# A change to a kernel

A Trainium2 kernel in raw Bass. Each change is traced through the code before it is run; then its result is given, and at the end why.

## The inputs

From the reference program:

~~~python
kernel_name = 'mk_perceiver_d2_seqx_r4_3cf217'
~~~

The reference program's inputs, by name, type and shape:

~~~text
x: float32 [128, 32, 256]
ctx_1024: float32 [128, 257, 256]
mask_BxSxS2_ik1: int32 [128, 32, 257]
L0_xattn_Wq: float32 [256, 256]
L0_xattn_bq: float32 [256]
L0_xattn_Wk: float32 [256, 256]
L0_xattn_bk: float32 [256]
L0_xattn_Wv: float32 [256, 256]
L0_xattn_bv: float32 [256]
L0_xattn_Wo: float32 [256, 256]
L0_xattn_bo: float32 [256]
L0_attn_W_in: float32 [512, 256]
L0_attn_conv_w: float32 [256, 3]
L0_attn_W_x: float32 [96, 256]
L0_attn_W_dt: float32 [256, 64]
L0_attn_b_dt: float32 [256]
L0_attn_A_log: float32 [256, 16]
L0_attn_D_param: float32 [256]
L0_attn_W_C: float32 [256, 16]
L0_attn_W_out: float32 [256, 256]
L0_ffn_w1: float32 [1024, 256]
L0_ffn_b1: float32 [1024]
L0_ffn_w2: float32 [256, 1024]
L0_ffn_b2: float32 [256]
L1_xattn_Wq: float32 [256, 256]
L1_xattn_Wk: float32 [256, 256]
L1_xattn_Wv: float32 [256, 256]
L1_xattn_Wo: float32 [256, 256]
L1_attn_w_qkv: float32 [256, 768]
L1_attn_w_proj: float32 [256, 256]
L1_attn_b_proj: float32 [256]
L1_ffn_switch_w: float32 [256, 8]
L1_ffn_switch_b: float32 [8]
L1_ffn_w1: float32 [8, 256, 1024]
L1_ffn_b1: float32 [8, 1024]
L1_ffn_w2: float32 [8, 1024, 256]
L1_ffn_b2: float32 [8, 256]
~~~

## The kernel

This version passes the check below. Parts that the changes do not touch are left out, as marked.

~~~python
from contextlib import ExitStack
import numpy as np
import concourse.bass as bass
from concourse import mybir
F32 = mybir.dt.float32
F16 = mybir.dt.float16
F8 = mybir.dt.float8e4
BF16 = mybir.dt.bfloat16
I32 = mybir.dt.int32
U32 = mybir.dt.uint32
ALU = mybir.AluOpType
ACT = mybir.ActivationFunctionType
AX = mybir.AxisListType
P = 128
D = 256
NB, T, S2 = 128, 32, 257
TOK = NB * T
NT = TOK // P
H, DH = 16, 16
GB = P // T
C = D // P
# ... lines 22 to 25 left out
def wait(eng, sem, value):
    if isinstance(value, int) and value <= 0:
        return
    eng.wait_ge(sem, value)
# ... lines 30 to 51 left out
    def sb(self, name, shape, dt):
        return self.ctx.enter_context(self.nc.sbuf_tensor(f"{self.name}_{name}", shape, dt))
    def ps(self, name, shape, dt=F32):
        return self.ctx.enter_context(self.nc.psum_tensor(f"{self.name}_{name}", shape, dt))
    def sem(self, name):
        sem = self.ctx.enter_context(self.nc.semaphore(f"{self.name}_{name}"))
        self.numbers.append(sem.num)
        return sem
# ... lines 60 to 65 left out
def begin_layer(nc, name, xres, norm, pairs):
    with ExitStack() as ctx:
# ... lines 68 to 78 left out
        def _(act):
            for n, (_, h, _, scale) in enumerate(pairs):
                act.wait_ge(landed[n], 16)
                act.activation(stage[n][:], stage[n][:], ACT.Copy, scale=scale).then_inc(scaled, 1)
                act.wait_ge(scaled, n + 1)
                act.activation(h[:], stage[n][:], ACT.Copy).then_inc(hi_done, 1)
# ... lines 85 to 93 left out
class Statistics:
# ... lines 95 to 98 left out
    def __call__(self, dve, xres, norm):
# ... lines 100 to 115 left out
        for _ in range(3):
            did(dve.tensor_tensor(t, y, y, ALU.mult))
            did(dve.tensor_tensor(t, t, v, ALU.mult))
            did(dve.tensor_scalar(u, t, -0.5, 1.5, ALU.mult, ALU.add))
# ... lines 120 to 127 left out
def masked_attention(nc, d, xres, con, norm):
    RG, LAST = 2, S2 - 1
    SC = 0.25 / (WS * WS)
    NK, NV, NP, NW = 4, 4, 3, 3
    with ExitStack() as ctx:
        sp = Space(nc, ctx, "x0")
        sb, ps, sem = sp.sb, sp.ps, sp.sem
        pre = "L0_xattn_"
        W = {k: (sb(f"w{k}h", [P, C, D], F16), sb(f"w{k}l", [P, C, D], F16)) for k in "qkvo"}
        begin_layer(nc, "x0w", xres, norm, [(d[pre + "W" + k], *W[k], WS) for k in "qkvo"])
        def parts(name, shape, turns):
            return [(sb(f"{name}h{n}", shape, F16), sb(f"{name}l{n}", shape, F16)) for n in range(turns)]
        bq, bk, bv = (sb(f"b{k}", [P, C], F32) for k in "qkv")
        bo = sb("bo", [P, D], F32)
        eye_q, head_rows = sb("eye_q", [P, T], F32), sb("head_rows", [P, 64], F32)
        ctx32 = [sb(f"ctx32_{n}", [P, GB, C, LAST], F32) for n in range(2)]
        ctxp = parts("ctx", [P, GB, C, LAST], 2)
# ... lines 145 to 152 stand in the diff
        lastv = [sb(f"lastv{n}", [P, GB, 4], F32) for n in range(2)]
        xn = sb("xn", [P, D], F32)
        (xnp,), (qp,) = parts("xn", [P, C, P], 1), parts("q", [P, C, P], 1)
        qbd = parts("qbd", [P, C, GB, 4, T], 2)
        K, V = parts("k", [P, C, LAST], NK), [sb(f"v{n}", [P, 2, D], F32) for n in range(NV)]
        prob = [sb(f"prob{n}", [P, 4, S2], F32) for n in range(NP)]
# ... lines 159 to 176 stand in the diff
        norm_tile = LayerNorm(sp, xres, norm)
        xnT_mm, xn_hi, xn_lo = sem("xnT_mm"), sem("xn_hi"), sem("xn_lo")
        q_mm, q_hi, q_lo, qbd_ready = sem("q_mm"), sem("q_hi"), sem("q_lo"), sem("qbd_ready")
        sx_mm, last_done, placed = sem("sx_mm"), sem("last_done"), sem("placed")
# ... lines 181 to 187 stand in the diff
        block = ctx.enter_context(nc.Block())
        SLOTS = range(NB + 2 * GB)
        def batch(f, b):
            if 0 <= b < NB:
                f(b)
        def group(f, g):
            if 0 <= g < NT:
# ... lines 195 to 202 stand in the diff
            return oT[m // 2 % 2][:, :, 2 * (m % 2):2 * (m % 2) + 2, :]
        @block.sync
        def _(sync):
            for t, k in ((bq, "q"), (bk, "k"), (bv, "v")):
                sync.dma_start(t[:], d[pre + "b" + k]).then_inc(const_in, 16)
            sync.dma_start(bo[:], d[pre + "bo"].rearrange("(a n) -> a n", a=1).to_broadcast([P, D])).then_inc(const_in, 16)
            sync.dma_start(eye_q[:], d["x0_eye_q"]).then_inc(const_in, 16)
            sync.dma_start(head_rows[:], d["x0_head_rows"]).then_inc(const_in, 16)
            sync.dma_start(last32[:], d["ctxLast"]).then_inc(const_in, 16)
            def load(g):
                wait(sync, ctx_split, (g - 1) * GB)
                sync.dma_start(ctx32[g % 2][:], d["ctxT"][g][:, :, :, 0:LAST]).then_inc(ctx_in[g % 2], 16)
            def load_mask(g):
                wait(sync, mask_done, g)
# ... lines 217 to 238 stand in the diff
                g, j = b // GB, b % GB
                hi, lo = ctxp[g % 2]
                pool.wait_ge(ctx_in[g % 2], 16 * (g // 2 + 1))
                wait(pool, v_mm, b - 7)
                src = ctx32[g % 2][:, j]
                pool.tensor_scalar(hi[:, j], src, 1.0, 1.0, ALU.mult, ALU.mult).then_inc(ctx_hi, 1)
                pool.wait_ge(ctx_hi, b + 1)
                pool.tensor_tensor(lo[:, j], src, hi[:, j], ALU.subtract).then_inc(ctx_split, 1)
            def spread(g):
# ... lines 248 to 250 left out
                for k in range(2):
                    src = qp[k][:].rearrange("p c (j q) -> p (c j) q", q=T)
                    pool.tensor_tensor(
                        qbd[g % 2][k][:].rearrange("p c j h q -> p (c j) h q"),
                        src.unsqueeze(2).to_broadcast([P, C * GB, 4, T]),
                        con["mask4h"][:].unsqueeze(1).unsqueeze(3).to_broadcast([P, C * GB, 4, T]), ALU.mult)\
                        .then_inc(qbd_ready, 1)
# ... lines 258 to 280 stand in the diff
                pool.tensor_tensor(row, row, bo[:], ALU.add).then_inc(bo_added, 1)
            for t in kxp:
                pool.memset(t[:], 0.0).then_inc(kx_zeroed, 1)
            pool.wait_ge(const_in, 112)
            for b in range(2):
                split(b)
            spread(0)
            for b in range(2, GB):
                split(b)
# ... lines 290 to 296 stand in the diff
                if j == 0:
                    group(spread_sums, g - 1)
                if j == 1:
                    group(add_bo, g)
                batch(place_last, b + 1)
        @block.tensor
        def _(pe):
            def products(out, lhs, rhs):
                prods = [p for a, b in zip(lhs, rhs) for p in split_products(a, b)]
                for m, (a, b) in enumerate(prods):
                    last = pe.matmul(out, a, b, start=m == 0, stop=m == len(prods) - 1)
                return last
            def part(pair, f):
                return (f(pair[0]), f(pair[1]))
            def last_keys():
                pe.wait_ge(last_lo, 1)
                for h in range(C):
                    last = products(psK[:, h * NB:(h + 1) * NB],
# ... lines 315 to 322 stand in the diff
                wait(pe, last_done, g)
                for c in range(C):
                    last = pe.transpose(psA[:, c * P:(c + 1) * P], xn[:, c * P:(c + 1) * P], con["ident"][:])
                last.then_inc(xnT_mm, 1)
            def queries(g):
                pe.wait_ge(xn_lo, g + 1)
                for h in range(C):
                    last = products(psA[:, h * P:(h + 1) * P],
                                    [part(W["q"], lambda w: w[:, c, h * P:(h + 1) * P]) for c in range(C)],
                                    [part(xnp, lambda x: x[:, c, :]) for c in range(C)])
# ... lines 333 to 342 stand in the diff
                wait(pe, o_norm, g - 1)
                if g == 0:
                    pe.wait_ge(kx_lo, 1)
                for j in range(GB):
                    for c in range(C):
                        last = products(psX[:, j * 4:j * 4 + 4].rearrange("p (r c) -> p c r", r=RG)[:, c, :],
# ... lines 349 to 351 left out
            def output(g):
                pe.wait_ge(ob_lo, g + 1)
                wait(pe, last_done, min(g + 3, NT))
                products(psA, [part(obp, lambda o: o[:, c, :]) for c in range(C)],
                         [part(W["o"], lambda w: w[:, c, :]) for c in range(C)]).then_inc(wo_mm, 1)
            def keys(b):
# ... lines 358 to 361 left out
                for h in range(C):
                    last = products(psK[:, h * LAST:(h + 1) * LAST],
                                    [part(W["k"], lambda w: w[:, cc, h * P:(h + 1) * P]) for cc in range(C)],
                                    [part(ctxp[b // GB % 2], lambda x: x[:, b % GB, cc, :]) for cc in range(C)])
                last.then_inc(k_mm, 1)
            def values(b):
                if b == 0:
                    pe.wait_ge(vx_done, 1)
                wait(pe, v_out, b)
                for kt in range(2):
                    last = products(psV[:, kt * D:(kt + 1) * D],
                                    [part(ctxp[b // GB % 2], lambda x: x[:, b % GB, cc, kt * P:(kt + 1) * P]) for cc in range(C)],
                                    [part(W["v"], lambda w: w[:, cc, :]) for cc in range(C)])
                last.then_inc(v_mm, 1)
            def scores(b):
# ... lines 377 to 381 left out
                for c in range(C):
                    for q, k in ((0, 0), (0, 1), (1, 0)):
                        for r in range(RG):
                            rows = slice(64 * r, 64 * r + 64)
                            to = r * 512 + c * LAST
                            last = pe.matmul(psS[:, to:to + LAST],
# ... lines 388 to 390 left out
            def turn(b):
# ... lines 392 to 394 left out
                for kt in range(2):
                    for s in range(4):
                        last = pe.transpose(psT[:, kt * 512 + s * P:kt * 512 + (s + 1) * P],
                                            prob[b % NP][:, s, kt * P:(kt + 1) * P], con["ident"][:])
                last.then_inc(t_mm, 1)
            def attend(b):
# ... lines 401 to 407 stand in the diff
                    for c in range(C):
# ... lines 409 to 423 stand in the diff
            keys(0)
            queries(0)
            keys(1)
            last_scores(0)
            for b in SLOTS:
                g, j = b // GB, b % GB
                batch(scores, b)
                if j == 0:
                    group(output, g - 2)
                batch(keys, b + 2)
# ... lines 434 to 439 left out
                batch(turn, b - 1)
                batch(values, b)
                if j == 0:
                    group(xnT, g + 1)
                batch(attend, b - 2)
        @block.scalar
        def _(act):
            def hi_xn(g):
                act.wait_ge(xnT_mm, g + 1)
                wait(act, q_mm, g)
                act.activation(flat(xnp[0]), psA, ACT.Copy).then_inc(xn_hi, 1)
# ... lines 451 to 463 left out
            def take_v(b):
                act.wait_ge(v_mm, b + 1)
                wait(act, pv_mm, b - NV + 1)
                act.activation(flat(V[b % NV]), psV[:], ACT.Copy).then_inc(v_out, 1)
            def exps(b):
                if b % GB == 0:
                    wait(act, sums_done, b // GB - 1)
                for s in range(4):
                    act.wait_ge(s_min, 4 * b + s + 1)
                    last = act.activation(prob[b % NP][:, s, :], prob[b % NP][:, s, :], ACT.Exp, bias=nm[b % NP][:, s:s + 1],
                                          scale=-1.0, accum_out=sm[b // GB % 2][:, b % GB, s:s + 1])
                last.then_inc(exp_done, 1)
            def take_pT(b):
                act.wait_ge(t_mm, b + 1)
                wait(act, pv_mm, b - NW + 1)
                act.activation(pT[b % NW][:, 0, :], psT[:, 0:512], ACT.Copy).then_inc(pt_first, 1)
            def extract(m):
                act.wait_ge(pv_mm, 2 * m + 2)
                wait(act, ob_hi, m // 2 - 1)
                act.activation(pair_of(m), own_cols(0), ACT.Copy, scale=con["mask4"][:, 0:1]).then_inc(o_part, 1)
# ... lines 484 to 493 left out
            act.activation(lastp[0][:], last32[:], ACT.Copy).then_inc(last_hi, 1)
            act.wait_ge(bias_ready, 3)
            act.wait_ge(kx_zeroed, 2)
            act.wait_ge(kx_mm, 1)
            for h in range(C):
                for r in range(RG):
                    rows = slice(64 * r, 64 * r + 64)
                    last = act.activation(kxp[0][rows, h, r, :], psK[rows, h * NB:(h + 1) * NB], ACT.Identity,
# ... lines 502 to 508 stand in the diff
            hi_k(1)
            for b in SLOTS:
                g, j = b // GB, b % GB
                if b % 2 == 0 and 0 <= b - 4 < NB:
                    extract((b - 4) // 2)
                batch(exps, b)
                batch(take_pT, b - 1)
                if j == 1:
                    group(hi_q, g + 1)
                batch(hi_k, b + 2)
# ... lines 519 to 522 left out
                batch(take_v, b)
        @block.vector
        def _(dve):
            def lo_xn(g):
                dve.wait_ge(xn_hi, g + 1)
                dve.tensor_tensor(flat(xnp[1]), psA, flat(xnp[0]), ALU.subtract).then_inc(xn_lo, 1)
            def lo_q(g):
                dve.wait_ge(q_hi, g + 1)
                for h in range(C):
                    last = dve.scalar_tensor_tensor(qp[1][:, h, :], psA[:, h * P:(h + 1) * P], bq[:, h:h + 1],
                                                    qp[0][:, h, :], ALU.add, ALU.subtract)
# ... lines 534 to 537 left out
            def last_values(g):
# ... lines 539 to 541 left out
                dve.scalar_tensor_tensor(lastv[g % 2][:], psX.rearrange("p (j s) -> p j s", j=GB), -SC,
                                         mlast[g % 2][:].unsqueeze(2).to_broadcast([P, GB, 4]),
                                         ALU.mult, ALU.add).then_inc(last_done, 1)
            def minima(b):
# ... lines 546 to 548 left out
                for s in range(4):
                    dve.tensor_tensor_reduce(prob[b % NP][:, s, 0:LAST], psS[:, s * LAST:(s + 1) * LAST],
                                             masked[g % 2][:, j, :], -SC, lastv[g % 2][:, j, s:s + 1], ALU.add, ALU.min,
                                             nm[b % NP][:, s:s + 1]).then_inc(s_min, 1)
            def take_pT(b):
                dve.wait_ge(t_mm, b + 1)
                wait(dve, pv_mm, b - NW + 1)
                dve.tensor_copy(pT[b % NW][:, 1, :], psT[:, 512:1024]).then_inc(pt_second, 1)
            def lo_k(b):
                dve.wait_ge(k_hi, b + 1)
                wait(dve, s_mm, b - NK + 1)
                for h in range(C):
                    last = dve.scalar_tensor_tensor(K[b % NK][1][:, h, :], psK[:, h * LAST:(h + 1) * LAST], bk[:, h:h + 1],
                                                    K[b % NK][0][:, h, :], ALU.add, ALU.subtract)
                last.then_inc(k_lo, 1)
            def extract(m):
                for h in range(1, 4):
                    dve.wait_ge(o_part, 3 * m + h)
                    last = dve.scalar_tensor_tensor(pair_of(m), own_cols(h), con["mask4"][:, h:h + 1], pair_of(m),
                                                    ALU.mult, ALU.add)
                    last.then_inc(o_part if h < 3 else o_ext, 1)
# ... lines 570 to 576 stand in the diff
                dve.reciprocal(sm[g % 2][:], sm[g % 2][:]).then_inc(share_done, 1)
            def to_add(g):
                dve.wait_ge(mask_in, 64 * (g + 1))
                dve.tensor_scalar(mlast[g % 2][:], mraw[:, :, LAST], 0.0, BIG * SC, ALU.is_gt, ALU.mult)
                dve.tensor_scalar(masked[g % 2][:], mraw[:, :, 0:LAST], 0.0, -BIG, ALU.is_gt, ALU.mult).then_inc(mask_done, 1)
# ... lines 582 to 585 left out
            def residual(g):
                dve.wait_ge(wo_mm, g + 1)
                dve.wait_ge(bo_added, g + 1)
                row = xres[:, g * D:(g + 1) * D]
                dve.scalar_tensor_tensor(row, psA, 1.0 / (WS * WS), row, ALU.mult, ALU.add).then_inc(x_done, 1)
# ... lines 591 to 595 left out
            dve.tensor_tensor(lastp[1][:], last32[:], lastp[0][:], ALU.subtract).then_inc(last_lo, 1)
            ln(0)
            dve.wait_ge(kx_hi, 1)
            for h in range(C):
                for r in range(RG):
                    rows = slice(64 * r, 64 * r + 64)
                    last = dve.scalar_tensor_tensor(kxp[1][rows, h, r, :], psK[rows, h * NB:(h + 1) * NB], bk[rows, h:h + 1],
                                                    kxp[0][rows, h, r, :], ALU.add, ALU.subtract)
# ... lines 604 to 633 left out
def sigmoid_attention(nc, d, xres, con, norm):
    RG, LAST = 2, S2 - 1
    SC = 0.25 / (WS * WS)
    with ExitStack() as ctx:
        sp = Space(nc, ctx, "x1")
        sb, ps, sem = sp.sb, sp.ps, sp.sem
        pre = "L1_xattn_"
        W = {k: (sb(f"w{k}h", [P, C, D], F16), sb(f"w{k}l", [P, C, D], F16)) for k in "qkvo"}
# ... lines 642 to 647 left out
        (lastp,) = parts("last", [P, C, NB], 1)
        kx = sb("kx", [P, C, NB], F32)
        (vxp,) = parts("vx", [P, D], 1)
        vxr = [sb(f"vxr{n}", [64, GB, D], F16) for n in range(2)]
# ... lines 652 to 657 left out
        K, V = parts("k", [P, C, LAST], 4), parts("v", [P, 2, D], 4)
        pT = parts("pT", [P, RG, 2, C * P], 4)
# ... lines 660 to 663 left out
        vx_dram = nc.dram_tensor("x1_vx", (2, NB, D), F16, kind="Internal").ap()
        psK, psV, psO, psM = ps("psK", [P, 512]), ps("psV", [P, 512]), ps("psO", [P, 512]), ps("psM", [P, 512])
        psS = [ps(f"psS{n}", [P, RG * 512]) for n in range(2)]
        psA, psX = psM[:, 0:256], psM[0:64, 256:384]
        const_in, ctx_in = sem("const_in"), [sem(f"ctx_in{n}") for n in range(2)]
        vx_out, vxr_in = sem("vx_out"), [sem(f"vxr_in{n}") for n in range(2)]
        pool_passed, sync_passed = sem("pool_passed"), sem("sync_passed")
        last_hi, last_lo, kx_mm, kx_done, vx_mm, vx_hi, vx_lo = (sem(k) for k in (
# ... lines 672 to 678 left out
        s_mm, sig_done, pt_hi, pt_lo, pv_mm = (sem(k) for k in ("s_mm", "sig_done", "pt_hi", "pt_lo", "pv_mm"))
        o_part, o_ext, ob_hi, ob_lo, wo_mm, x_done = (sem(k) for k in (
# ... lines 681 to 699 left out
        def _(sync):
# ... lines 701 to 708 left out
            def load_vx(i, gp):
                g = i * 2 + gp
                wait_apart(sync, vxm_ready, g - 1, sync_passed)
                for r in range(4):
                    src = vx_dram[r % 2:r % 2 + 1, bass.ds(g * GB, GB), :].to_broadcast([16, GB, D])
                    sync.dma_start(vxr[gp][16 * r:16 * r + 16], src).then_inc(vxr_in[gp], 16)
# ... lines 715 to 717 left out
            for k in range(2):
                sync.dma_start(vx_dram[k], vxp[k][:]).then_inc(vx_out, 16)
            sync.wait_ge(vx_out, 32)
# ... lines 721 to 727 left out
        def _(pool):
            def split(i, gp, j):
# ... lines 730 to 734 left out
                src = ctx32[gp][:, j]
                pool.tensor_scalar(hi[:, j], src, 1.0, 1.0, ALU.mult, ALU.mult).then_inc(ctx_hi, 1)
                pool.wait_ge(ctx_hi, b + 1)
                pool.tensor_tensor(lo[:, j], src, hi[:, j], ALU.subtract).then_inc(ctx_split, 1)
            def spread(i, gp):
# ... lines 740 to 742 left out
                for k in range(2):
                    src = qp[k][:].rearrange("p c (j q) -> p (c j) q", q=T)
# ... lines 745 to 749 left out
            def own_rows(i, gp):
                g = i * 2 + gp
                wait_apart(pool, vxr_in[gp], (i + 1) * 64, pool_passed)
                wait_apart(pool, pv_mm, (g - 1) * GB, pool_passed)
# ... lines 754 to 775 left out
        def _(pe):
            def products(out, lhs, rhs):
                prods = [p for a, b in zip(lhs, rhs) for p in split_products(a, b)]
                for m, (a, b) in enumerate(prods):
                    last = pe.matmul(out, a, b, start=m == 0, stop=m == len(prods) - 1)
                return last
            def part(pair, f):
                return (f(pair[0]), f(pair[1]))
            def last_keys():
# ... lines 785 to 790 left out
                products(psV[:, 0:D], [part(lastp, lambda x: x[:, cc, :]) for cc in range(C)],
                         [part(W["v"], lambda w: w[:, cc, :]) for cc in range(C)]).then_inc(vx_mm, 1)
# ... lines 793 to 815 left out
            def output(i, gp):
# ... lines 817 to 822 left out
                products(psA, [part(obp, lambda o: o[:, c, :]) for c in range(C)],
                         [part(W["o"], lambda w: w[:, c, :]) for c in range(C)]).then_inc(wo_mm, 1)
# ... lines 825 to 851 left out
            def scores(i, c):
# ... lines 853 to 857 left out
                for kt in range(2):
                    for half in range(C):
                        for k, q in ((0, 0), (0, 1), (1, 0)):
                            for r in range(RG):
                                rows = slice(64 * r, 64 * r + 64)
                                to = r * 512 + kt * 256 + half * P
# ... lines 864 to 868 left out
            def attend(i, c):
# ... lines 870 to 872 left out
                if j % 2 == 0:
                    wait(pe, o_ext, i * 4 + c // 2)
# ... lines 875 to 877 left out
                for kt in range(2):
                    for half in range(C):
                        to = (half * 2 + j % 2) * P
                        for v, p in ((0, 0), (0, 1), (1, 0)):
                            for r in range(RG):
                                pe.matmul(psO[64 * r:64 * r + 64, to:to + P],
# ... lines 884 to 886 left out
                                          skip_group_check=True)
                for half in range(C):
                    to = (half * 2 + j % 2) * P
# ... lines 890 to 892 left out
                last.then_inc(pv_mm, 1)
# ... lines 894 to 915 left out
        def _(act):
            def hi_xn(i, gp):
# ... lines 918 to 920 left out
                act.activation(flat(xnp[0]), psA, ACT.Copy).then_inc(xn_hi, 1)
            def hi_q(i, gp):
# ... lines 923 to 925 left out
                act.activation(flat(qp[0]), psA, ACT.Copy).then_inc(q_hi, 1)
            def last_probs(i, gp):
# ... lines 928 to 932 left out
                wait(act, pv_mm, (g - 1) * GB)
                act.activation(px3[gp][:], px32[:], ACT.Copy, scale=PS).then_inc(px_hi, 1)
# ... lines 935 to 938 left out
            def hi_pT(i, c):
                b = i * 8 + c
                act.wait_ge(sig_done, b + 1)
                wait(act, pv_mm, b - 3)
                act.activation(pT[c % 4][0][:].rearrange("p r k n -> p (r k n)"), psS[c % 2][:], ACT.Copy, scale=PS)\
                    .then_inc(pt_hi, 1)
            def hi_k(i, c):
# ... lines 946 to 948 left out
                act.activation(flat(K[c % 4][0]), psK[:], ACT.Copy).then_inc(k_hi, 1)
            def hi_v(i, c):
                b = i * 8 + c
                act.wait_ge(v_mm, b + 1)
                wait(act, pv_mm, b - 3)
                act.activation(flat(V[c % 4][0]), psV[:], ACT.Copy).then_inc(v_hi, 1)
            def extract(i, c):
                gp, jp = c // 4, c % 4 // 2
                act.wait_ge(pv_mm, i * 8 + c + 2)
                act.activation(pair_of(oT[gp], jp), own_cols(0), ACT.Copy,
                               scale=con["mask4"][:, 0:1]).then_inc(o_part, 1)
            def hi_ob(i, gp):
                g = i * 2 + gp
                act.wait_ge(o_ext, (g + 1) * 2)
                wait(act, wo_mm, g)
                act.activation(flat(obp[0]), oT[gp][:].rearrange("p c j t -> p (c j t)"), ACT.Copy, scale=1.0 / PS).then_inc(ob_hi, 1)
            act.wait_ge(const_in, 48)
            act.activation(lastp[0][:], last32[:], ACT.Copy).then_inc(last_hi, 1)
            act.wait_ge(kx_mm, 1)
            act.activation(flat(kx), psK[:, 0:C * NB], ACT.Copy).then_inc(kx_done, 1)
            act.wait_ge(vx_mm, 1)
            act.activation(vxp[0][:], psV[:, 0:D], ACT.Copy).then_inc(vx_hi, 1)
# ... lines 971 to 994 left out
        def _(dve):
# ... lines 996 to 999 left out
            def lo_xn(i, gp):
                g = i * 2 + gp
                dve.wait_ge(xn_hi, g + 1)
                dve.tensor_tensor(flat(xnp[1]), psA, flat(xnp[0]), ALU.subtract).then_inc(xn_lo, 1)
            def lo_q(i, gp):
                g = i * 2 + gp
                dve.wait_ge(q_hi, g + 1)
                dve.tensor_tensor(flat(qp[1]), psA, flat(qp[0]), ALU.subtract).then_inc(q_lo, 1)
# ... lines 1008 to 1019 left out
            def lo_pT(i, c):
                b = i * 8 + c
                dve.wait_ge(pt_hi, b + 1)
                wait(dve, pv_mm, b - 3)
# ... lines 1024 to 1031 left out
            def lo_v(i, c):
                b = i * 8 + c
                dve.wait_ge(v_hi, b + 1)
                wait(dve, pv_mm, b - 3)
                dve.tensor_tensor(flat(V[c % 4][1]), psV[:], flat(V[c % 4][0]), ALU.subtract).then_inc(v_lo, 1)
            def extract(i, c):
# ... lines 1038 to 1040 left out
                for h in range(1, 4):
                    dve.wait_ge(o_part, q * 3 + h)
                    last = dve.scalar_tensor_tensor(dst, own_cols(h), con["mask4"][:, h:h + 1], dst,
                                                    ALU.mult, ALU.add)
                    last.then_inc(o_part if h < 3 else o_ext, 1)
# ... lines 1046 to 1051 left out
            def residual(i, gp):
                g = i * 2 + gp
                dve.wait_ge(wo_mm, g + 1)
                row = xres[:, bass.ds(g * D, D)]
                dve.scalar_tensor_tensor(row, psA, 1.0 / (WS * WS), row, ALU.mult, ALU.add).then_inc(x_done, 1)
            dve.wait_ge(last_hi, 1)
            dve.tensor_tensor(lastp[1][:], last32[:], lastp[0][:], ALU.subtract).then_inc(last_lo, 1)
            ln(0, 0)
            dve.wait_ge(vx_hi, 1)
            dve.tensor_tensor(vxp[1][:], psV[:, 0:D], vxp[0][:], ALU.subtract).then_inc(vx_lo, 1)
# ... lines 1062 to 1090 left out
def quantized_ffn(nc, d, xres, con, norm):
    SPAN, HC = 4, 8
    NI = NT // 8
    with ExitStack() as ctx:
        sp = Space(nc, ctx, "f0")
        sb, ps, sem = sp.sb, sp.ps, sp.sem
# ... lines 1097 to 1123 left out
        def _(sync):
            sync.dma_start(w2[:], d["L0_ffn_w2"].rearrange("(k p) o -> p k o", p=P)).then_inc(const_in, 16)
            sync.dma_start(b1[:], d["L0_ffn_b1"]).then_inc(const_in, 16)
            sync.dma_start(b2[:], d["L0_ffn_b2"].rearrange("(a n) -> a n", a=1).to_broadcast([P, D])).then_inc(const_in, 16)
# ... lines 1128 to 1171 left out
        def _(act):
            act.wait_ge(const_in, 48)
            def hi_xn(i, c):
# ... lines 1175 to 1177 left out
                act.activation(xnp[gp][0][:, :, t * P:(t + 1) * P], psX[:, 0:D].rearrange("p (c t) -> p c t", c=C),
                               ACT.Copy).then_inc(xn_hi, 1)
# ... lines 1180 to 1197 left out
        def _(dve):
# ... lines 1199 to 1210 left out
            def residual(i, c):
# ... lines 1212 to 1214 left out
                dve.tensor_tensor(y16[c % 2][:], psY[c % 2][:, 0:D], b2q[:], ALU.add).then_inc(y_done, 1)
                dve.wait_ge(y_done, n + 1)
                row = xres[:, bass.ds(n * D, D)]
                dve.tensor_tensor(row, row, y16[c % 2][:], ALU.add).then_inc(x_done, 1)
# ... lines 1219 to 1234 left out
def begin_state_space(nc, d, xres, norm, Wt, Wz, Wx, Wdt, Wc, Wout):
    pre = "L0_attn_"
    with ExitStack() as ctx:
# ... lines 1238 to 1255 left out
        def _(sync):
            for n, (to, src) in enumerate(loads):
                sync.dma_start(to, src).then_inc(landed[n], 16)
        @block.scalar
        def _(act):
            for n, (src, to, load, tap) in enumerate(parts):
# ... lines 1262 to 1264 left out
                act.activation(src, src, ACT.Copy, scale=WS).then_inc(scaled, 1)
                act.wait_ge(scaled, n + 1)
                act.activation(to[0][:], src, ACT.Copy).then_inc(hi_done, 1)
        @block.gpsimd
        def _(pool):
# ... lines 1270 to 1274 left out
            for n, (src, to, _, _) in enumerate(parts):
                pool.wait_ge(hi_done, n + 1)
                pool.tensor_tensor(to[1][:], src, to[0][:], ALU.subtract).then_inc(lo_done, 1)
# ... lines 1278 to 1281 left out
def state_space(nc, d, xres, con, norm):
# ... lines 1283 to 1286 left out
    with ExitStack() as ctx:
        sp = Space(nc, ctx, "m0")
        sb, ps, sem = sp.sb, sp.ps, sp.sem
# ... lines 1290 to 1311 left out
        S = [sb(f"s{n}", [P, J, NS, T], F32) for n in range(3)]
# ... lines 1313 to 1340 left out
        def _(pool):
# ... lines 1342 to 1353 left out
            def spread_b(n, t):
# ... lines 1355 to 1357 left out
                for k in range(2):
                    pool.tensor_tensor(Bd[n % 3][k][:, t], Bt[k][:, t, :].unsqueeze(2).to_broadcast([P, NS, T]),
                                       own_t[:].unsqueeze(1).to_broadcast([P, NS, T]), ALU.mult).then_inc(bd_done, 1)
# ... lines 1361 to 1365 left out
            def halve(n, h, p):
# ... lines 1367 to 1369 left out
                pool.tensor_tensor(lower, lower, upper, ALU.add).then_inc(half_done, 1)
# ... lines 1371 to 1376 left out
            def residual(n):
                pool.wait_ge(o_done, n + 1)
                row = xres[:, n * 2 * D:(n + 1) * 2 * D]
                pool.tensor_tensor(row, row, o[:], ALU.add).then_inc(x_done, 1)
# ... lines 1381 to 1397 left out
        def _(pe):
            def products(out, lhs, rhs, first=True, last=True):
                prods = [p for a, b in zip(lhs, rhs) for p in split_products(a, b)]
                for m, (a, b) in enumerate(prods):
                    done = pe.matmul(out, a, b, start=first and m == 0, stop=last and m == len(prods) - 1)
                return done
            def part(pair, f):
                return (f(pair[0]), f(pair[1]))
# ... lines 1406 to 1517 left out
        def _(act):
            act.wait_ge(const_in, 64)
            act.activation(rate[:], a_log[:], ACT.Exp).then_inc(rate_exp, 1)
            def hi_xn(n):
                act.wait_ge(xnT_mm, n + 1)
                wait(act, z_mm, n)
                act.activation(flat(xnp[0]), psX[:], ACT.Copy).then_inc(xn_hi, 1)
# ... lines 1525 to 1531 left out
            def hi_pb(n):
# ... lines 1533 to 1536 left out
                act.activation(Bt[0][:].rearrange("p t n -> p (t n)"), psP[:, ST:ST + 2 * NS], ACT.Copy).then_inc(pb_hi, 1)
# ... lines 1538 to 1551 left out
            def take_c(n):
                act.wait_ge(c_mm, n + 1)
                wait(act, y_prod, n - 3)
                act.activation(Cm[n % 4][:], psP[:], ACT.Copy, scale=YS / (WS * WS * US)).then_inc(c_done, 1)
            def hi_uT(n):
                act.wait_ge(uT_mm, n + 1)
                wait(act, drive_mm, SLOTS * (n - 1))
                act.activation(flat(uT[n % 2][0]), psP[:], ACT.Copy, scale=US).then_inc(uT_hi, 1)
# ... lines 1560 to 1589 left out
        def _(dve):
# ... lines 1591 to 1606 left out
            def step_size(n):
# ... lines 1608 to 1611 left out
                dve.scalar_tensor_tensor(flat(dt[n % 2]), psZ[:], 1e-5, sp_a[:], ALU.add, ALU.add).then_inc(dt_done, 1)
            def scan(n, s):
# ... lines 1614 to 1619 left out
                dve.tensor_tensor_scan(states, rates, psD[at % 2][:], 0.0, ALU.mult, ALU.add).then_inc(scan_done, 1)
# ... lines 1621 to 1649 left out
def self_attention(nc, d, xres, con, norm):
# ... lines 1651 to 1653 left out
    with ExitStack() as ctx:
        sp = Space(nc, ctx, "a1")
        sb, ps, sem = sp.sb, sp.ps, sp.sem
# ... lines 1657 to 1666 left out
        V = parts("v", [P, GB, 2 * D], U)
        qbd = parts("qbd", [P, C, 2 * GB, 4, T], 2)
        prob = [sb(f"prob{n}", [P, V4 * GB, T], F32) for n in range(2)]
        mx, sm, rs = ([sb(f"{k}{n}", [P, V4 * GB], F32) for n in range(2)] for k in ("mx", "sm", "rs"))
        (pT,) = parts("pT", [P, V4, 4 * T], 1)
# ... lines 1672 to 1674 left out
        psS, psO = ps("psS", [P, 2, 512]), ps("psO", [P, 1024])
# ... lines 1676 to 1683 left out
        pv_mm, o_part, o_ext, ob_hi, ob_lo = (sem(k) for k in ("pv_mm", "o_part", "o_ext", "ob_hi", "ob_lo"))
# ... lines 1685 to 1701 left out
        def _(pool):
# ... lines 1703 to 1721 left out
            def add_bias(i, c):
                g = i * 2 * U + c
                pool.wait_ge(norm_tile.done, g + 1)
                row = xres[:, bass.ds(g * D, D)]
                pool.tensor_tensor(row, row, b_proj[:], ALU.add).then_inc(b_added, 1)
# ... lines 1727 to 1748 left out
        def _(pe):
            def products(out, lhs, rhs):
                prods = [p for a, b in zip(lhs, rhs) for p in split_products(a, b)]
                for m, (a, b) in enumerate(prods):
                    last = pe.matmul(out, a, b, start=m == 0, stop=m == len(prods) - 1)
                return last
            def part(pair, f):
                return (f(pair[0]), f(pair[1]))
# ... lines 1757 to 1765 left out
            def qk(i, c, first, psum, taken, ahead, done):
                n = i * U + c
                pe.wait_ge(xn_lo, n + 1)
                wait(pe, taken, n + ahead)
# ... lines 1770 to 1849 left out
        def _(act):
# ... lines 1851 to 1893 left out
            def extract(i, c):
# ... lines 1895 to 1897 left out
                src = psO[:].rearrange("p (n h t) -> p n h t", h=4, t=T)
# ... lines 1899 to 1925 left out
        def _(dve):
# ... lines 1927 to 1967 left out
            def extract(i, c):
                g = i * 2 * U + c
                src = psO[:].rearrange("p (n h t) -> p n h t", h=4, t=T)
# ... lines 1971 to 1980 left out
            def residual(i, c):
# ... lines 1982 to 1984 left out
                row = xres[:, bass.ds(g * D, D)]
# ... lines 1986 to 2013 left out
def experts(nc, d, xres, con, norm, out):
    E, F = 8, 1024
    FC = F // P
    SLOTS = (TOK + E * (P - 1)) // P
    PIECE = C * F
    ROW = D + 4
    assert FC * D == PIECE and SLOTS == 39
    with ExitStack() as ctx:
        sp = Space(nc, ctx, "e1")
        sb = sp.sb
        W = (sb("wh", [P, 2 * E * PIECE], F16), sb("wl", [P, 2 * E * PIECE], F16))
# ... lines 2025 to 2029 left out
def sort_tokens(nc, d, xres, con, norm, W, b1, b2, owner, rows_dram):
    E, SLOTS, PIECE = 8, owner.shape[1], 2048
    ID, ROW = D + 1, D + 4
    NPIECE = 2 * E
    U, ROUNDS = 8, NPIECE // 4
    with ExitStack() as ctx:
        sp = Space(nc, ctx, "e1r")
        sb, ps, sem = sp.sb, sp.ps, sp.sem
# ... lines 2038 to 2052 left out
        row = [sb(f"row{n}", [P, ROW], F32) for n in range(U - 3)] + [*xn_row, pad]
# ... lines 2054 to 2249 left out
def expert_tiles(nc, con, W, b1, b2, owner, rows_dram, out):
    SLOTS, PIECE, FC, U = owner.shape[1], 2048, 8, 8
    PROB, ID, MEAN, RSTD, ROW = D, D + 1, D + 2, D + 3, D + 4
    with ExitStack() as ctx:
        sp = Space(nc, ctx, "e1t")
        sb, ps, sem = sp.sb, sp.ps, sp.sem
        row = [sb(f"row{n}", [P, ROW], F32) for n in range(U)]
# ... lines 2257 to 2450 left out
        con = {"ident": sp.sb("ident", [P, P], F32),
               "mask4h": sp.sb("mask4h", [P, 4], F16), "row4": sp.sb("row4", [P, GB], F32), "phi": sp.sb("phi", [P, T], F32),
               "mask4": sp.sb("mask4", [P, 4], F32)}
# ... lines 2454 to 2483 left out
def constants():
    p = np.arange(P)
    mask4 = ((p[:, None] % 64) // DH == np.arange(4)[None, :]).astype(np.float32)
    row, col = np.arange(64), np.arange(D)
# ... lines 2488 to 2502 left out
def layouts(inputs):
# ... lines 2504 to 2523 left out
    E = w1.shape[0]
# ... lines 2525 to 2540 left out
~~~

## The check

Each version is built for the chip and then run in the instruction-level simulator with its race detector on. The run must end, and the outputs must be finite and agree with the reference within bounds. A version can fail by a data race, a semaphore race, a deadlock, NaN or inf, wrong values, a read of memory that it has not written, or a refusal by the build. The simulator fills memory that was never written with NaN and refuses most reads of bytes that still belong to an earlier tile.

## Change 1, to the kernel above

~~~diff
--- before.py
+++ after.py
@@ -145,8 +145,7 @@
         last32 = sb("last32", [P, C, NB], F32)
         (lastp,) = parts("last", [P, C, NB], 1)
         (kxp,) = parts("kx", [P, C, RG, NB], 1)
-        vx32 = sb("vx32", [P, D], F32)
-        vxr = [sb(f"vxr{n}", [P, GB, D], F32) for n in range(2)]
+        vx = sb("vx", [P, NT, C, GB], F32)
         mraw = sb("mraw", [P, GB, S2], I32)
         masked = [sb(f"masked{n}", [P, GB, LAST], F32) for n in range(2)]
         mlast = [sb(f"mlast{n}", [P, GB], F32) for n in range(2)]
@@ -159,18 +158,17 @@
         nm = [sb(f"nm{n}", [P, 4], F32) for n in range(NP)]
         sm = [sb(f"sm{n}", [P, GB, 4], F32) for n in range(2)]
         pT = [sb(f"pT{n}", [P, 2, 512], F32) for n in range(NW)]
-        pv32 = [sb(f"pv32_{n}", [P, D], F32) for n in range(3)]
-        sums = sb("sums", [P, 4, GB, T], F32)
+        plast = [sb(f"plast{n}", [P, GB, 4], F32) for n in range(2)]
+        sums, lasts = sb("sums", [P, 4, GB, T], F32), sb("lasts", [P, 4, GB, T], F32)
+        term = sb("term", [P, C, GB, T], F32)
         oT = [sb(f"oT{n}", [P, C, GB, T], F32) for n in range(2)]
         ob = sb("ob", [P, C, P], F32)
         (obp,) = parts("ob", [P, C, P], 1)
-        vx_dram = nc.dram_tensor("x0_vx", (NB, D), F32, kind="Internal").ap()
         psK, psV, psO, psM = ps("psK", [P, 512]), ps("psV", [P, 512]), ps("psO", [P, 512]), ps("psM", [P, 512])
         psS, psT = ps("psS", [P, 1024]), ps("psT", [P, 1024])
         psA, psX = psM[:, 0:256], psM[:, 256:272]
         const_in, bias_ready, kx_zeroed = sem("const_in"), sem("bias_ready"), sem("kx_zeroed")
         ctx_in, mask_in = [sem(f"ctx_in{n}") for n in range(2)], sem("mask_in")
-        vx_out, vxr_in = sem("vx_out"), [sem(f"vxr_in{n}") for n in range(2)]
         last_hi, last_lo, kx_mm, kx_hi, kx_lo, vx_mm, vx_done = (sem(k) for k in (
             "last_hi", "last_lo", "kx_mm", "kx_hi", "kx_lo", "vx_mm", "vx_done"))
         mask_done, ctx_hi, ctx_split = sem("mask_done"), sem("ctx_hi"), sem("ctx_split")
@@ -181,7 +179,8 @@
         k_mm, k_hi, k_lo, v_mm, v_out = (sem(k) for k in ("k_mm", "k_hi", "k_lo", "v_mm", "v_out"))
         s_mm, s_min, exp_done, t_mm, pt_first, pt_second = (sem(k) for k in (
             "s_mm", "s_min", "exp_done", "t_mm", "pt_first", "pt_second"))
-        pv_last, pv_mm, o_part, o_ext = sem("pv_last"), sem("pv_mm"), sem("o_part"), sem("o_ext")
+        taken, pv_mm, o_part, o_ext = sem("taken"), sem("pv_mm"), sem("o_part"), sem("o_ext")
+        lasts_done, term_done, term_added = sem("lasts_done"), sem("term_done"), sem("term_added")
         sums_done, sum_mm, share_done, o_norm, ob_ready, ob_hi, ob_lo = (sem(k) for k in (
             "sums_done", "sum_mm", "share_done", "o_norm", "ob_ready", "ob_hi", "ob_lo"))
         wo_mm, bo_added, x_done = sem("wo_mm"), sem("bo_added"), sem("x_done")
@@ -195,8 +194,6 @@
                 f(g)
         def flat(t):
             return t[:].rearrange("p a b -> p (a b)")
-        def strips(t):
-            return t.rearrange("p (r c) -> p c r", r=RG)
         def own_cols(h):
             return psO[:].rearrange("p (c j h t) -> p c j h t", c=C, h=4, t=T)[:, :, :, h, :]
         def pair_of(m):
@@ -217,22 +214,13 @@
                 src = d["mask"][g * GB:(g + 1) * GB].rearrange("j q k -> q j k")
                 for h in range(4):
                     sync.dma_start(mraw[T * h:T * h + T], src).then_inc(mask_in, 16)
-            def load_vx(g):
-                wait(sync, pv_last, (g - 1) * GB)
-                src = vx_dram[g * GB:(g + 1) * GB, :].rearrange("(a j) n -> a j n", a=1).to_broadcast([P, GB, D])
-                sync.dma_start(vxr[g % 2][:], src).then_inc(vxr_in[g % 2], 16)
             load(0)
             load_mask(0)
             load(1)
-            sync.wait_ge(vx_done, 1)
-            sync.dma_start(vx_dram, vx32[:]).then_inc(vx_out, 16)
-            sync.wait_ge(vx_out, 16)
-            load_vx(0)
             for g in range(1, NT):
                 if g + 1 < NT:
                     load(g + 1)
                 load_mask(g)
-                load_vx(g)
         @block.gpsimd
         def _(pool):
             def split(b):
@@ -258,23 +246,20 @@
             def place_last(b):
                 pool.wait_ge(last_done, b // GB + 1)
                 wait(pool, t_mm, b - NP + 1)
-                wait(pool, pv_last, b - NP + 1)
                 pool.tensor_copy(prob[b % NP][:, :, LAST], lastv[b // GB % 2][:, b % GB, :]).then_inc(placed, 1)
-            def value_last(b):
-                g, j = b // GB, b % GB
+            def take_last(b):
                 pool.wait_ge(exp_done, b + 1)
-                pool.wait_ge(vxr_in[g % 2], 16 * (g // 2 + 1))
-                wait(pool, pv_mm, b - 2)
-                pool.tensor_tensor(pv32[b % 3][:].rearrange("p (c r n) -> p c r n", c=C, r=RG),
-                                   vxr[g % 2][:, j, :].rearrange("p (c r n) -> p c r n", c=C, r=RG),
-                                   strips(prob[b % NP][:, :, LAST]).unsqueeze(3).to_broadcast([P, C, RG, 64]), ALU.mult)\
-                    .then_inc(pv_last, 1)
+                pool.tensor_copy(plast[b // GB % 2][:, b % GB, :], prob[b % NP][:, :, LAST]).then_inc(taken, 1)
             def spread_sums(g):
                 pool.wait_ge(share_done, g + 1)
                 wait(pool, sum_mm, g)
                 pool.tensor_tensor(sums[:], eye_q[:].unsqueeze(1).unsqueeze(1).to_broadcast([P, 4, GB, T]),
                                    sm[g % 2][:].rearrange("p j s -> p s j").unsqueeze(3).to_broadcast([P, 4, GB, T]),
                                    ALU.mult).then_inc(sums_done, 1)
+                pool.wait_ge(taken, (g + 1) * GB)
+                pool.tensor_tensor(lasts[:], eye_q[:].unsqueeze(1).unsqueeze(1).to_broadcast([P, 4, GB, T]),
+                                   plast[g % 2][:].rearrange("p j s -> p s j").unsqueeze(3).to_broadcast([P, 4, GB, T]),
+                                   ALU.mult).then_inc(lasts_done, 1)
             def add_bo(g):
                 pool.wait_ge(norm_tile.done, g + 1)
                 row = xres[:, g * D:(g + 1) * D]
@@ -290,7 +275,7 @@
             place_last(0)
             for b in SLOTS:
                 g, j = b // GB, b % GB
-                batch(value_last, b - 1)
+                batch(take_last, b - 1)
                 if j == 2:
                     group(spread, g + 1)
                 batch(split, b + GB)
@@ -315,8 +300,11 @@
                                     [part(W["k"], lambda w: w[:, cc, h * P:(h + 1) * P]) for cc in range(C)],
                                     [part(lastp, lambda x: x[:, cc, :]) for cc in range(C)])
                 last.then_inc(kx_mm, 1)
-                products(psV[:, 0:D], [part(lastp, lambda x: x[:, cc, :]) for cc in range(C)],
-                         [part(W["v"], lambda w: w[:, cc, :]) for cc in range(C)]).then_inc(vx_mm, 1)
+                for h in range(C):
+                    last = products(psV[:, h * NB:(h + 1) * NB],
+                                    [part(W["v"], lambda w: w[:, cc, h * P:(h + 1) * P]) for cc in range(C)],
+                                    [part(lastp, lambda x: x[:, cc, :]) for cc in range(C)])
+                last.then_inc(vx_mm, 1)
             def xnT(g):
                 pe.wait_ge(norm_tile.done, g + 1)
                 wait(pe, x_done, g - 2)
@@ -333,10 +321,12 @@
                 last.then_inc(q_mm, 1)
             def denominators(g):
                 pe.wait_ge(sums_done, g + 1)
+                pe.wait_ge(lasts_done, g + 1)
                 wait(pe, q_lo, min(g + 3, NT))
-                for r in range(RG):
-                    last = pe.matmul(psA[64 * r:64 * r + 64, :], head_rows[:],
-                                     sums[:, 2 * r:2 * r + 2].rearrange("p c j t -> p (c j t)"), start=True, stop=True)
+                for to, src in ((0, sums), (256, lasts)):
+                    for r in range(RG):
+                        last = pe.matmul(psM[64 * r:64 * r + 64, to:to + 256], head_rows[:],
+                                         src[:, 2 * r:2 * r + 2].rearrange("p c j t -> p (c j t)"), start=True, stop=True)
                 last.then_inc(sum_mm, 1)
             def last_scores(g):
                 pe.wait_ge(qbd_ready, 2 * (g + 1))
@@ -401,7 +391,6 @@
                 pe.wait_ge(v_out, b + 1)
                 pe.wait_ge(pt_first, b + 1)
                 pe.wait_ge(pt_second, b + 1)
-                pe.wait_ge(pv_last, b + 1)
                 if b % 2 == 0:
                     wait(pe, o_ext, b // 2)
                 for kt in range(2):
@@ -409,15 +398,10 @@
                         to = (c * 2 + b % 2) * P
                         for r in range(RG):
                             s = r * C + c
-                            pe.matmul(psO[64 * r:64 * r + 64, to:to + P],
-                                      V[b % NV][:, kt, c * P + 64 * r:c * P + 64 * r + 64], pT[b % NW][:, kt, s * P:(s + 1) * P],
-                                      start=b % 2 == 0 and kt == 0 and c == 0, stop=False, skip_group_check=True)
-                for c in range(C):
-                    to = (c * 2 + b % 2) * P
-                    for r in range(RG):
-                        last = pe.matmul(psO[64 * r:64 * r + 64, to:to + P],
-                                         pv32[b % 3][:, c * P + 64 * r:c * P + 64 * r + 64], con["ident"][:],
-                                         start=False, stop=True, skip_group_check=True)
+                            last = pe.matmul(psO[64 * r:64 * r + 64, to:to + P],
+                                             V[b % NV][:, kt, c * P + 64 * r:c * P + 64 * r + 64],
+                                             pT[b % NW][:, kt, s * P:(s + 1) * P],
+                                             start=b % 2 == 0 and kt == 0 and c == 0, stop=kt == 1, skip_group_check=True)
                 last.then_inc(pv_mm, 1)
             last_keys()
             xnT(0)
@@ -502,7 +486,9 @@
                                           bias=bk[rows, h:h + 1])
             last.then_inc(kx_hi, 1)
             act.wait_ge(vx_mm, 1)
-            act.activation(vx32[:], psV[:, 0:D], ACT.Copy).then_inc(vx_done, 1)
+            for h in range(C):
+                last = act.activation(vx[:, :, h, :], psV[:, h * NB:(h + 1) * NB].rearrange("p (g j) -> p g j", j=GB), ACT.Copy)
+            last.then_inc(vx_done, 1)
             hi_xn(0)
             hi_k(0)
             hi_q(0)
@@ -570,7 +556,14 @@
             def normalise(g):
                 dve.wait_ge(sum_mm, g + 1)
                 dve.wait_ge(o_ext, 2 * g + 2)
+                dve.wait_ge(vx_done, 1)
+                dve.tensor_tensor(term[:].rearrange("p c j t -> p (c j) t"), psM[:, 256:512].rearrange("p (n t) -> p n t", t=T),
+                                  vx[:, g].rearrange("p c j -> p (c j)").unsqueeze(2).to_broadcast([P, C * GB, T]), ALU.mult)\
+                    .then_inc(term_done, 1)
+                dve.wait_ge(term_done, g + 1)
                 row = oT[g % 2][:].rearrange("p c j t -> p (c j t)")
+                dve.tensor_tensor(row, row, term[:].rearrange("p c j t -> p (c j t)"), ALU.add).then_inc(term_added, 1)
+                dve.wait_ge(term_added, g + 1)
                 dve.tensor_tensor(row, row, psA, ALU.mult).then_inc(o_norm, 1)
             def shares(g):
                 dve.wait_ge(exp_done, (g + 1) * GB)
~~~

### Trace

1. The diff, hunk by hunk.
- SBUF: `vx32` and `vxr` give way to `vx` [P, NT, C, GB]; `pv32` gives way to `plast[2]`, `lasts`, `term`. `vx_dram`, `vx_out`, `vxr_in` are removed.
- Semaphores: `pv_last` becomes `taken`; `lasts_done`, `term_done`, `term_added` are new. `strips` is removed.
- Sync: `load_vx` and the DRAM round trip go.
- Pool: `place_last` loses `wait(pool, pv_last, b - NP + 1)`; `value_last` becomes `take_last`, a copy of `prob[b % NP][:, :, LAST]` into `plast`; `spread_sums` also writes `lasts`.
- PE: `last_keys` writes `psV` as two [P, NB] blocks; `denominators` also writes `psM[:, 256:512]`; `attend` loses its `pv_last` wait and the identity matmuls.
- ACT: `vx` is filled from `psV`.
- DVE: `normalise` forms `term` from `psM[:, 256:512]` and `vx`, and adds it into `oT`.

2. Constants and space. GB = 4, NT = 32, NB = 128, NP = 3, C = 2, RG = 2. Removed per partition: 1024 + 8192 + 3072 bytes. Added: 1024 + 128 + 2048 + 1024 bytes. SBUF shrinks, PSUM is the same eight banks. Shapes agree: `psM[:, 256:512]` is [P, 8, 32], as is `term`; `vx[:, g]` flattens to 8 contiguous elements; `src[:, 2r:2r+2]` gives 256 columns. The `term` instruction has one PSUM input, and the pool instructions touch only SBUF.

3. Pool order in slot b: `take_last(b - 1)`, possibly `spread`, `split(b + 4)`, `spread_sums(g - 1)` or `add_bo(g)`, then `place_last(b + 1)`. `take_last(x)` reads `prob[x % 3][:, :, LAST]` in slot x + 1. The next write of those bytes is `place_last(x + 3)` in slot x + 2. With numbers: `take_last(0)` in slot 1, `place_last(3)` in slot 2, both on `prob[0]`; `take_last(60)` and `place_last(63)`; last, `take_last(124)` and `place_last(127)`.

4. Is that write ordered after the read? The old line `wait(pool, pv_last, b - NP + 1)` gave, for b = 3, `pv_last >= 1`, the completion of the reader of batch 0. No wait on `taken` replaces it. The remaining waits are `last_done >= b // GB + 1` and `t_mm >= b - 2`. For b = 3, `t_mm >= 1` is `turn(0)`, in PE slot 1. Its waits (lines 392 to 394) are left out, the diff does not touch them, and `taken` is a new name, so no direct wait on it is there. `last_done >= 1` comes from `last_values(0)`, which precedes `place_last(0)` and so precedes the read.

5. Does another pool wait close it? Between `take_last(0)` and `place_last(3)` stand the rest of slot 1, `split(5)`, `add_bo(0)`, `place_last(2)`, then `take_last(1)`, `spread(1)`, `split(6)`. `split(5)` waits `ctx_hi >= 6` on its own `tensor_scalar`, which is issued after `take_last(0)` on the same queue. That wait stood there while the passing code still carried the `pv_last` wait. The Trainium skill, page "GPSIMD Engine Reference", warns that consecutive Pool instructions are no barrier between the Q7 cores, but says each core serves its own 16 partitions and moves to the next instruction after finishing its share, and an instruction completes when all eight cores are done. So `ctx_hi >= 6` implies each core has passed `take_last(0)`, and both copies are partition-local. Near the end, `split(b + 4)` stops at b = 123: `take_last(123)` in slot 124 and `take_last(124)` in slot 125 have no such wait before `place_last(126)` and `place_last(127)`; only `spread_sums(30)`, waiting `taken >= 124`, covers the first. `take_last(124)` against `place_last(127)` rests on queue order alone: a write after a read with no semaphore.

6. `taken` in `spread_sums`. In slot 4 (g = 1, j = 0) `take_last(3)` is issued first and brings `taken` to 4, and `spread_sums(0)` waits `taken >= 4`. In slot 128 `take_last(127)` gives 128 = 32 × 4. The count fits, so this wait cannot hang.

7. `plast` reuse. `spread_sums(0)` reads `plast[0]` in slot 4, and `take_last(8)` rewrites it in slot 9. `spread_sums(1)` in slot 8 first waits `sum_mm >= 1`, and `denominators(0)` now waits `lasts_done >= 1`. That chain orders the read before the rewrite. The same `wait(pool, sum_mm, g)` orders the new write of `lasts` after the PE read of the group before.

8. `psM` is one bank of 512 fp32. `psX = psM[:, 256:272]` now overlaps the new output `psM[:, 256:512]`. `last_scores(G)` writes `psX`, DVE `last_values(G)` reads it and increments `last_done`. `denominators(g)` waits `sums_done`, `lasts_done` and `q_lo >= min(g + 3, NT)`; it has no wait on `last_done`. `q_lo >= 3` for g = 0 is `lo_q(2)`, and `last_scores(2)` needs `qbd_ready >= 6` from `spread(2)` in pool slot 6. `last_scores(g)` waits `o_norm >= g - 1`, so `last_scores(2)` waits for `normalise(0)`, which waits `sum_mm >= 1`. Hence `denominators(0)` comes before `last_scores(2)`, and the new read of `psM[:, 256:512]` in `normalise(0)` ends before `psX` is rewritten.

9. The earlier side: does `last_values(1)` finish before `denominators(0)` writes columns 256 to 271? `xnT(2)` has `wait(pe, last_done, g)`, so `last_done >= 2`, and `xnT(2)` leads through `queries(2)` to `q_lo >= 3`. That line closes it for g up to 29. For g = 30, `q_lo >= 32` gives only `last_done >= 31`, but `last_values(31)` must be done. PE issues `output(29)` in slot 124 with `wait(pe, last_done, min(g + 3, NT))` = 32; `denominators(30)` needs `spread_sums(30)` of pool slot 124. Its place in the PE loop (lines 434 to 439) is left out. By the pattern above, `denominators(g)` follows `queries(g + 2)`, which follows `xnT(g + 2)` at the end of slot 4g + 4, so it falls after `output(g - 1)` at the start of that slot, and the wait holds.

10. Written bits. All four `denominators` matmuls use `start=True, stop=True` and accumulate nothing, so clearing the bank's bits leaves the earlier data readable. In `attend`, the first matmul per half starts the bank, kt = 0 overwrites on clear bits, kt = 1 adds. Removing the identity matmuls leaves this sound.

11. `vx` and `term`. ACT writes both halves of `vx` after `vx_mm`, `normalise` waits `vx_done >= 1`, and `values(0)` keeps its `vx_done` wait. `term_done` and `term_added` order the DVE reads after writes. The rewrite of `term` in `normalise(g + 1)` waits `sum_mm >= g + 2`; `denominators(g + 1)` follows `last_scores(g + 2)`, which waited `o_norm >= g + 1`. The chain covers it.

12. Values. `lasts` has index s = r × 2 + c, as `sums` does, so `psM` rows 64r.. and columns (c j t) hold the last key's probability; `vx[p, g, c, j]` holds feature c × 128 + p of batch 4g + j. The term matches the removed matmuls and is added before the scaling by `psA`.

13. Weighing. Counts, shapes, values and the PSUM overlap close on printed waits. The one place left open is the dropped wait in `place_last`: `take_last(124)` reads `prob[1][:, :, LAST]` and `place_last(127)` rewrites it with no semaphore chain between them, where the passing code had one. The forecast is a data race there, with a pass possible if queue order on Pool is accepted for a write after a read.

Verdict before the run: it fails with a data race (chance of passing: 42 in 100).

### Result

The version failed with a data race.

~~~text
RaceCondition: Single-core race (core 0)
WRITE(x0_prob1) without proper synchronization with prior op READ(x0_prob1) which is Pool instruction #676, but this WRITE is only synchronized with Pool instructions through #675.
Prior Instruction I-2103 :  PL TensorCopy wait:S[x0_exp_done]>=125 out=[dt.float32@x0_plast1_set:[[16, 128], [1, 4]]] in=[dt.float32@x0_prob1_set+256:[[1028, 128], [257, 4]]]  update:S[x0_taken]++1
Current Instruction I-2113 :  PL TensorCopy wait:S[x0_t_mm]>=125 out=[dt.float32@x0_prob1_set+256:[[1028, 128], [257, 4]]] in=[dt.float32@x0_lastv1_set+12:[[16, 128], [1, 4]]]  update:S[x0_placed]++1
~~~

## Trying a fix

Steps 4 and 5 found this fault. The prior operation, I-2103 with `x0_exp_done` at 125, is `take_last(124)`; the current one, I-2113 with `x0_t_mm` at 125, is `place_last(127)`. The write on `x0_prob1` needs the completion of #676, hence a wait on `taken` in `place_last`.

~~~diff
--- before.py
+++ after.py
@@ -247,4 +247,5 @@
                 pool.wait_ge(last_done, b // GB + 1)
                 wait(pool, t_mm, b - NP + 1)
+                wait(pool, taken, b - NP + 1)
                 pool.tensor_copy(prob[b % NP][:, :, LAST], lastv[b // GB % 2][:, b % GB, :]).then_inc(placed, 1)
             def take_last(b):
~~~

For batch 127 the new wait asks `taken >= 125`, which `take_last(124)` supplies in slot 125, before `place_last(127)` in slot 126. Batches 0 to 2 ask for nothing, so no deadlock is added. The removed `pv_last` wait had the same count and order. The main risk left is a hidden fault over `psM[:, 256:512]`, whose ordering partly rests on left-out PE lines; the printed waits make a pass likely. Chance of passing: 88 in 100.

The patched version passed the check.

The run confirms that the added wait removes the reported race and that no other fault stops the check; the patched version was not run on a chip. The patch cures the fault with a real ordering. It keeps the whole change, and gives up only the freedom of `place_last(b)` to start before `take_last(b - 3)` has completed. The printed lines show no other place to mend.

## Why change 1 failed

The deciding rule comes from the race detector's message: the write must be ordered, by a wait or an explicit drain, after the completion of the earlier read, or of a later compute instruction of the reader's queue, and the issue order of Pool's queue does not count. Before the change `wait(pool, pv_last, b - NP + 1)` protected every trip, the last ones included.

The Trainium skill, page "GPSIMD Engine Reference", describes the hazard between different cores. Both copies start at partition 0, so each core rewrites partitions it read itself, which is not the case of that hazard. The failing version was not run on a chip.

The trace in hindsight. The forecast was right. Steps 4 and 5 decide the case and hold: the first found the dropped wait without a successor, the second ran the tail and found the pair that rests on queue order alone.

The result settles the doubt of step 13: the race detector does not accept Pool queue order for this write after a read.

Step 4 left the waits of `turn` unseen, and step 9 guessed the place of `denominators` in the left-out PE loop, so step 13 says too much where it has the PSUM overlap close on printed waits. The chain in step 11 misses the last trip, since `denominators(31)` has no `last_scores(32)` to follow. Its conclusion holds all the same, because `normalise(g)` itself ends its read of `term` with `dve.wait_ge(term_added, g + 1)`. The patched version keeps the overlap of `psX` with `psM[:, 256:512]` unchanged and passed, so the simulator found no fault there.

To carry over. When a reader of a rotating buffer is replaced and its semaphore renamed, check that the writer's wait on the old semaphore gets a successor, or that other waits order the pair on every trip, even where both run on Pool. Run the last trips by hand, where other waits that happen to cover the pair have stopped.
